# A change to a kernel

A Trainium2 kernel in raw Bass. Each change is traced through the code before it is run; then its result is given, and at the end why.

## The inputs

From the reference program:

~~~python
kernel_name = 'mk_vit_tower_d2_tok_img256_r4_9b9c5b'
~~~

The reference program's inputs, by name, type and shape:

~~~text
x: float32 [64, 64, 64, 1]
L0_tok_p_w: float32 [32, 3]
L0_tok_p_b: float32 [32]
L0_tok_fw: float32 [4, 2, 32, 32, 12, 12, 2]
L0_tok_w1_w: float32 [4, 32, 32]
L0_tok_w1_b: float32 [4, 32]
L0_tok_w2_w: float32 [4, 32, 32]
L0_tok_w2_b: float32 [4, 32]
L0_tok_q1_w: float32 [4, 32]
L0_tok_q1_b: float32 [4]
L0_tok_q2_w: float32 [1, 4]
L0_tok_q2_b: float32 [1]
L0_attn_W_Q: float32 [64, 64]
L0_attn_W_K: float32 [64, 64]
L0_attn_W_V: float32 [64, 64]
L0_ffn_gate_w: float32 [64, 8]
L0_ffn_gate_b: float32 [8]
L0_ffn_W1: float32 [8, 64, 128]
L0_ffn_b1: float32 [8, 128]
L0_ffn_W2: float32 [8, 128, 64]
L0_ffn_b2: float32 [8, 64]
L1_attn_Wq: float32 [64, 64]
L1_attn_Wk: float32 [64, 64]
L1_attn_Wv: float32 [64, 64]
L1_attn_Wo: float32 [64, 64]
L1_ffn_router_w: float32 [8, 64]
L1_ffn_w1: float32 [8, 64, 64]
L1_ffn_b1: float32 [8, 64]
L1_ffn_w2: float32 [8, 64, 64]
L1_ffn_b2: float32 [8, 64]
~~~

## The kernel

This version passes the check below. Parts that the changes do not touch are left out, as marked.

~~~python
import concourse.bass as bass
from concourse import mybir
from contextlib import ExitStack
import numpy as np
B, S, C, L, M, MID = 64, 64, 32, 4, 12, 4
KX = 2 * M
NC_, BH, BQ = 8, 2, 4
CH = BH * BQ
NB = B // BQ
OG = 8
O4, Y32 = 4, 32
COLS = BQ * BH * S
SPEC = B * M
HALF = SPEC // 2
UNITS = NC_ * OG
def dft_constants():
    n = np.arange(S)
    kx = np.concatenate([np.arange(M), np.arange(S - M, S)])
    ky = np.arange(M)
    rt = np.sqrt(S)
    wx = 2 * np.pi * np.outer(kx, n) / S
    wy = 2 * np.pi * np.outer(ky, n) / S
# ... lines 23 to 69 left out
    for name, a, shape in (("inv_y", U_SCALE * inv_y, (128, 256)), ("fwd_y", F_SCALE * fwd_y, (128, 192))):
# ... lines 71 to 74 left out
T_SCALE, U_SCALE, F_SCALE, Q_SCALE = 4.0, 8.0, 8.0, 16.0
R_SCALE = T_SCALE * U_SCALE
G_SCALE = R_SCALE * F_SCALE
H_SCALE = R_SCALE * Q_SCALE
CREDIT = 8
def wait_apart(eng, sem, value, stood):
    eng.wait_ge(sem, value)
    eng.sem_inc(stood, 1)
def fno(nc, d, out):
    f32, f16 = mybir.dt.float32, mybir.dt.float16
    ALU, ACT = mybir.AluOpType, mybir.ActivationFunctionType
    ctx = ExitStack()
    with ctx:
        sb = lambda n, s, t=f32: ctx.enter_context(nc.sbuf_tensor(n, s, t))
        sem = lambda n: ctx.enter_context(nc.semaphore(n))
        bank = [ctx.enter_context(nc.psum_tensor(f"bank{i}", [128, 512], f32)) for i in range(8)]
        Yd = nc.dram_tensor("y_spectrum", (4, M, C, NB, M * BQ), f32, kind="Internal").ap()
        Sd = nc.dram_tensor("r_spectrum", (4, M, C, NB, M * BQ), f32, kind="Internal").ap()
# ... lines 93 to 95 left out
        inv_y = [sb(f"inv_y{i}", [128, 2, 128], f16) for i in "hl"]
        fwd_y = [sb(f"fwd_y{i}", [128, 2, 96], f16) for i in "hl"]
# ... lines 98 to 100 left out
        Sp = sb("S_spec", [128, M, NB, M, BQ])
        Wm = sb("W_modes", [128, M, M, 64])
        acc = sb("head_acc", [128, NC_, 2, COLS])
# ... lines 104 to 106 left out
        q_st = [sb(f"q_st{i}", [128, OG, 128], f16) for i in "hl"]
# ... lines 108 to 111 left out
        t1 = [sb(f"t1{i}", [128, 2, COLS], f16) for i in "hl"]
        r = [sb(f"r{i}", [128, 2, 2, COLS], f16) for i in "hl"]
        gs = sb("gs", [128, 2, BQ, 2, 48])
        ss = sb("ss", [96, 2, 16, M, BQ])
        tok = sb("tok", [128, 32, 64])
        q2s, q2b, q2c = sb("q2s_sb", [128, 1]), sb("q2b_sb", [128, 1]), sb("q2c", [128, Y32])
        ident = sb("ident", [128, 128])
# ... lines 119 to 123 left out
        grid_l, gl = yin_flat[0:3, 0:256], yin_flat[0:3, 256:512]
        pexp, p12, first_y = gs_flat[0:33, 0:128], gs_flat[0:33, 128:131], gs_flat[:, 136:184]
        grid_r, g2 = gs_flat[0:3, 192:256], gs_flat[:, 256:384]
        ld, ld_x = sem("constants_loaded"), sem("image_loaded")
        zero = sem("zeroed")
        pre = sem("first_spectrum_stored")
        p_pe, p_ev = sem("prologue_product"), sem("prologue_evacuated")
# ... lines 131 to 134 left out
        pe_mix, ev_a, ev_b = sem("modes_mixed"), sem("mixed_evac_g0"), sem("mixed_evac_g1")
# ... lines 136 to 148 left out
        LOADS_X = ["xT", "first_y", "fwd_x"]
        LOADS = ["inv_x", "inv_y_h", "inv_y_l", "fwd_y_h", "fwd_y_l", "eye", "sign", "q1a", "bias_s", "bias_1",
# ... lines 151 to 157 left out
        LOADED = 16 * len(LOADS)
# ... lines 159 to 235 left out
        @block.gpsimd
        def _(pool):
            def load_modes(l):
                for x in range(M):
                    pool.dma_start(Wm[:, x].rearrange("p k o -> p (k o)"),
                                   d["w_modes"][bass.ds(l * 128, 128), x * 768:(x + 1) * 768]).then_inc(wm_l[x], 16)
            def sign_modes(l):
                for x in range(M):
                    wait_apart(pool, wm_l[x], l * 16 + 16, stood)
                    w = Wm[:, x, :, 0:32]
                    nc.gpsimd.tensor_scalar(w, w, sign[:, 0:1], None, ALU.mult).then_inc(wm_s, 1)
            nc.gpsimd.memset(sd[:], 0.0).then_inc(zero, 1)
            nc.gpsimd.memset(Sp[:], 0.0).then_inc(zero, 1)
            load_modes(0)
            pool.wait_ge(ld, LOADED)
            with pool.Fori(0, L - 1) as l:
                sign_modes(l)
                pool.wait_ge(pe_mix, (l + 1) * 2 * M + CREDIT)
                pool.wait_ge(pe_t, l * UNITS + OG)
                load_modes(l + 1)
            sign_modes(L - 1)
        @block.tensor
        def _(pe):
            mm = nc.tensor.matmul
            for s in (pe_w2, pe_mix, pe_w1, pe_s, pe_u, pe_g, pe_q):
                pe.sem_inc(s, CREDIT)
            pe.wait_ge(ld_x, 16 * len(LOADS_X))
            for t in range(32):
                c, bq = t // 4, t % 4
# ... lines 265 to 270 left out
            last.then_inc(p_pe, 1)
            pe.wait_ge(ld, LOADED)
            mm(bank[3][:, 0:128], pexp, q1a[:], start=True, stop=True).then_inc(p_pe, 1)
            pe.wait_ge(p_ev, 4)
            mm(bank[4][0:3, 0:128], p12, q1a[:], start=True, stop=True).then_inc(p_pe, 1)
            pe.wait_ge(p_ev, 6)
            for h in range(2):
                last = mm(bank[5][:, 64 * h:64 * h + 64], gl[:, 128 * h:128 * h + 128], grid_r, start=True, stop=True)
            last.then_inc(p_pe, 1)
            for i in range(2 * NC_):
                c, h = i // 2, i % 2
                pe.wait_ge(p_ev, 7 + i - 1 if i >= 2 else 7)
                mm(bank[(6, 2)[i % 2]][:], kb[:, 256 * (c % 2) + 128 * h:256 * (c % 2) + 128 * h + 128], xT[:, (c // 2) * COLS:(c // 2 + 1) * COLS], start=True, stop=True).then_inc(p_pe, 1)
            with pe.Fori(0, L) as l:
                U = l * UNITS
# ... lines 286 to 367 left out
                def s_product(u, og):
                    pe.wait_ge(ev_g, u + 1 + CREDIT)
                    pe.wait_ge(ev_s, u + CREDIT)
                    for k in range(2):
                        last = mm(bank[6][0:96, 0:192], fwd_x[:, k], gs[:, og % 2, :, k, :], start=(k == 0), stop=(k == 1))
                    last.then_inc(pe_s, 1)
# ... lines 374 to 396 left out
                g_product(e - 1, 7)
                s_product(e - 2, 6)
                s_product(e - 1, 7)
            pe.wait_ge(q2_d, 1)
            for i in range(NC_ // 2):
                pe.wait_ge(relu_d, 2 * i + 2)
                for j in range(4):
                    last = mm(bank[i][32 * j:32 * j + 32, :], q2c[:], acc[:, 2 * i + j // 2, j % 2, :], start=True, stop=True)
                last.then_inc(pe_f, 1)
            for i in range(NC_ // 2):
                pe.wait_ge(ev_f, i + 1)
                for bq in range(BQ):
                    last = nc.tensor.transpose(bank[4 + i][:, 128 * bq:128 * bq + 128], head[:, i, 128 * bq:128 * bq + 128], ident[:])
                last.then_inc(pe_f, 1)
        @block.scalar
        def _(act):
            cp = ACT.Copy
            for s in (ev_a, ev_th, ev_rh, ev_g):
                act.sem_inc(s, CREDIT)
            act.wait_ge(p_pe, 1)
            for i in range(2):
                nc.scalar.activation(g0.rearrange("p t r k -> p (t r k)")[:, i * 384:(i + 1) * 384], bank[i][:, 0:384], cp).then_inc(p_ev, 1)
            with act.Fori(0, L) as l:
                U = l * UNITS
                for i in range(2):
                    act.wait_ge(ev_qt, l * 2 + i + 1)
                    nc.scalar.activation(q_st[0][:, 4 * i:4 * i + 4].rearrange("p a b -> p (a b)"), q_tmp[:].rearrange("p a b -> p (a b)"), cp).then_inc(ev_qh, 1)
                for x in range(M):
                    for h in range(2):
                        act.wait_ge(pe_mix, l * 2 * M + 2 * x + h + 1 + CREDIT)
                        act.wait_ge(pe_w1, l * 2 * M + 2 * x + h - 1 + CREDIT)
                        nc.scalar.activation(ym[0:64, h].rearrange("p k b -> p (k b)"), bank[h][0:64, 0:HALF], cp).then_inc(ev_a, 1)
                def t1_high(u, og):
                    act.wait_ge(pe_t, u + 1)
                    act.wait_ge(pe_u, 2 * u - 2 + CREDIT)
                    nc.scalar.activation(t1[0][0:112, og % 2], bank[7][0:112, :], cp).then_inc(ev_th, 1)
                def r_high(u, og):
                    for h in range(2):
                        act.wait_ge(pe_u, 2 * u + h + 1 + CREDIT)
                        if h == 0:
                            act.wait_ge(pe_g, u - 1 + CREDIT)
                        nc.scalar.activation(r[0][:, og % 2, h], bank[1 + h][:], ACT.Relu).then_inc(ev_rh, 1)
                def g_copy(u, og):
                    act.wait_ge(pe_g, u + 1 + CREDIT)
                    act.wait_ge(pe_s, u - 1 + CREDIT)
                    nc.scalar.activation(gs[:, og % 2].rearrange("p a b c -> p (a b c)"), bank[5][:, 0:384], cp).then_inc(ev_g, 1)
                def slot(c, s, first):
                    u = U + c * OG + s
                    t1_high(u, s)
                    if not first or s >= 1:
                        r_high(u - 1, (s - 1) % OG)
                    if not first or s >= 2:
                        g_copy(u - 2, (s - 2) % OG)
                for s in range(OG):
                    slot(0, s, True)
                with act.Fori(1, NC_) as c:
                    for s in range(OG):
                        slot(c, s, False)
                e = U + UNITS
                r_high(e - 1, 7)
                g_copy(e - 2, 6)
                g_copy(e - 1, 7)
            for c in range(NC_):
                act.wait_ge(ev_q, (L - 1) * NC_ + c + 1 + CREDIT)
                v = acc[:, c].rearrange("p h n -> p (h n)")
                nc.scalar.activation(v, v, ACT.Relu).then_inc(relu_d, 1)
        @block.vector
        def _(dve):
            V = nc.vector
# ... lines 466 to 493 left out
            with dve.Fori(0, L) as l:
                U = l * UNITS
# ... lines 496 to 543 left out
                def s_copy(u, og, c_last):
                    dve.wait_ge(pe_s, u + 1 + CREDIT)
                    if og % 4 == 0:
                        dve.wait_ge(s_out[og // 4], l * NC_ * 32 + c_last * 32 + CREDIT)
                    V.tensor_copy(ss[:, og // 4, (og % 4) * 4:(og % 4) * 4 + 4].rearrange("p o k q -> p q (o k)"),
                                  bank[6][0:96, 0:192].rearrange("p (q n) -> p q n", q=BQ)).then_inc(ev_s, 1)
                def q_add(c):
                    dve.wait_ge(pe_q, l * NC_ + c + 1 + CREDIT)
                    for h in range(2):
                        v = acc[:, bass.ds(c, 1), h].rearrange("p c n -> p (c n)") if not isinstance(c, int) else acc[:, c, h]
                        last = V.tensor_tensor(v, v, bank[3 + h][:], ALU.add)
                    last.then_inc(ev_q, 1)
# ... lines 556 to 572 left out
                q_add(NC_ - 1)
                s_copy(e - 2, 6, NC_ - 1)
                s_copy(e - 1, 7, NC_ - 1)
            for i in range(NC_ // 2):
                dve.wait_ge(pe_f, i + 1)
                V.tensor_scalar(head[:, i], bank[i][:], q2b[:, 0:1], None, ALU.add).then_inc(ev_f, 1)
            for i in range(NC_ // 2):
                dve.wait_ge(pe_f, NC_ // 2 + i + 1)
                V.tensor_copy(tok[:, 8 * i:8 * i + 8].rearrange("p (c q) y -> p q c y", c=2),
                              bank[4 + i][:].rearrange("p (q c y) -> p q c y", q=BQ, c=2)).then_inc(ev_f, 1)
        all_images.__exit__(None, None, None)
        tokens(nc, d, tok, Sp[:].rearrange("p x b k q -> p (x b k q)"), Wm[:].rearrange("p x k o -> p (x k o)"),
               acc[:].rearrange("p c h n -> p (c h n)"), ident, bank, sb, sem, out)
D, E, G_TILES, STEPS = 64, 8, 4, 4
GT = G_TILES * 128
HID = 4
GAMMA, THETA, EPS, MIN_SUM = 0.96875, 10000.0, 1e-5, 1e-12
def token_constants():
# ... lines 591 to 601 left out
    return {"rope_cos": f(np.tile(cos, (2, 1))), "rope_sin": f(np.tile(sin, (2, 1))),
            "mask0": f(side(decay)), "mask1": f(side(causal)), "ident": f(np.eye(128))}
W64 = {"wqk0": 128, "wqks0": 128, "wv0": 64, "gate_w0": E, "w1_0": E * 128, "wqk1": 128, "gate_w1": E, "w1_1": E * D}
W64_AT = {n: sum(list(W64.values())[:k]) for k, n in enumerate(W64)}
W64_N = sum(W64.values())
def tokens(nc, d, tok, area_a, area_b, area_c, ident, bank, sb, sem, out):
    f32, f16 = mybir.dt.float32, mybir.dt.float16
    ALU, ACT, X_AXIS = mybir.AluOpType, mybir.ActivationFunctionType, mybir.AxisListType.X
    used = [0]
    def view(area, n, p=128):
        a = area[0:p, used[0]:used[0] + n]
        used[0] += n
        return a
    two = lambda a: a.rearrange("p (j n) -> p j n", j=2)
    x = view(area_a, 512).rearrange("p (j t d) -> p j t d", j=2, t=G_TILES)
    v = two(view(area_a, 1024))
    rope_a, rope_b = two(view(area_a, 1024)), two(view(area_a, 1024))
    q_t, k_t = two(view(area_a, 1024, 64)), two(view(area_a, 1024, 64))
    att = two(view(area_a, 1024))
    w64 = view(area_a, W64_N)
    used[0] = 0
    prod = view(area_b, 2048).rearrange("p (t n) -> p t n", t=G_TILES)
    stats = view(area_b, 48).rearrange("p (t n) -> p t n", t=8)
    mv = view(area_b, 16).rearrange("p (t n) -> p t n", t=8)
    rstd, var_eps = view(area_b, 8), view(area_b, 8)
    gate, prob, top, wgt = (view(area_b, 256).rearrange("p (t e) -> p t e", e=E) for _ in range(4))
    row_max, row_sum = view(area_b, 32), view(area_b, 32)
    mixed = view(area_b, 256)
    xs = view(area_b, 2048).bitcast(f16)
    b2f = view(area_b, 1024, 1)
    used[0] = 0
    hid = view(area_c, HID * GT).rearrange("p (j n) -> p j n", j=HID)
    hid_h, hid_l = (view(area_c, HID * GT // 2).bitcast(f16).rearrange("p (j n) -> p j n", j=HID) for _ in "hl")
    hid_bank = [bank[b] for b in (0, 1, 6, 7)]
    minus_half = sb("minus_half", [128, 8])
    w64_h, w64_l = sb("w64_h", [128, W64_N], f16), sb("w64_l", [128, W64_N], f16)
    w2_h = [sb(f"w2_h{n}", [128, 512], f16) for n in range(2)]
    w2_l = [sb(f"w2_l{n}", [128, 512], f16) for n in range(2)]
    wvo_h, wvo_l = sb("wvo_h", [128, D], f16), sb("wvo_l", [128, D], f16)
    b2hl = sb("b2hl", [33, 2, E * D], f16)
    ones = sb("ones33", [33, 128], f16)
    names = {"rope_cos": [128, D], "rope_sin": [128, D], "mask0": [128, 128], "mask1": [128, 128],
             "wv1_l": [64, 128], "wo1": [64, D], "gate_b": [128, E], "b1_0": [128, E], "b1_1": [128, E // 2]}
    c = {n: sb("c_" + n, shape) for n, shape in names.items()}
    w2f = [att[:, 0], att[:, 1]]
    loaded, wvo_p, split = sem("token_constants_loaded"), sem("wvo_product"), sem("weights_split")
    LOADED = 16 * (len(names) + 4)
    s = {}
    for kind, n in (("attn", 2), ("gatein", 2), ("moe", 2)):
        for i in range(n):
# ... lines 652 to 658 left out
    def group(a, i, j):
        return a[:, bass.ds(i * 8 + 4 * j, 4)]
    def w(n, half, a=0, b=None):
        at = W64_AT[n]
        return (w64_h, w64_l)[half][:, at + a:at + (W64[n] if b is None else b)]
    def steps(eng, first, body):
        first()
        with eng.Fori(0, STEPS - 1) as i:
            body(i, False)
        body(STEPS - 1, True)
    with nc.Block() as block:
        @block.sync
        def _(sp):
            for n in names:
                sp.dma_start(c[n][:], d[n]).then_inc(loaded, 16)
            sp.dma_start(w64, d["w64"]).then_inc(loaded, 16)
            for n in range(2):
                sp.dma_start(w2f[n], d[f"w2_{n}"]).then_inc(loaded, 16)
            sp.dma_start(b2f, d["b2"]).then_inc(loaded, 16)
            with sp.Fori(0, STEPS) as i:
                for j in range(2):
                    sp.wait_ge(s["moe1"]["h"], i * 2 + j + 1)
                    for bh in range(BH):
                        sp.dma_start(out[bass.ds(i * 4 + 2 * j + bh, 1)].rearrange("a q x y -> x (a q) y"),
                                     tok[64 * bh:64 * bh + 64, bass.ds(i * 8 + 4 * j, 4)]).then_inc(done, 16)
            sp.wait_ge(done, 16 * 4 * STEPS)
        @block.tensor
        def _(pe):
            mm = nc.tensor.matmul
            pe.wait_ge(loaded, LOADED)
            mm(bank[7][:, 0:D], c["wv1_l"][:], c["wo1"][:], start=True, stop=True).then_inc(wvo_p, 1)
            def transposes(m, i):
                for j in range(2):
                    wait_apart(pe, m["x"], i * 2 + j + 1, stood)
# ... lines 693 to 697 left out
            def with_tokens(o, w_h, w_l, cols):
                mm(o, w_h, cols, start=True, stop=False)
                return mm(o, w_l, cols, start=False, stop=True)
            def attention(n):
                m = s[f"attn{n}"]
                def body(i, last_step):
                    for j in range(2):
                        cols = xs[:, bass.ds(i * 1024 + 512 * j, 512)]
                        pe.wait_ge(m["xl"], i * 2 + j + 1)
                        last = with_tokens(bank[2 + j][:], w(f"wqk{n}", 0), w(f"wqk{n}", 1), cols)
                        if n == 0:
                            last = with_tokens(bank[4 + j][:], w("wqks0", 0), w("wqks0", 1), cols)
                        last.then_inc(m["qk"], 1)
                        for t in range(G_TILES):
                            tile = xs[:, bass.ds(i * 1024 + 512 * j + 128 * t, 128)]
                            o = bank[6 + j][:, t * D:(t + 1) * D]
                            mm(o, tile, w("wv0", 0) if n == 0 else wvo_h[:], start=True, stop=False)
                            last = mm(o, tile, w("wv0", 1) if n == 0 else wvo_l[:], start=False, stop=True)
                        last.then_inc(m["v"], 1)
                    if not last_step:
                        transposes(m, i + 1)
                    for j in range(2):
                        pe.wait_ge(m["q"], i * 2 + j + 1)
                        pe.wait_ge(m["k"], i * 2 + j + 1)
                        for t in range(G_TILES):
                            k = slice(t * 128, (t + 1) * 128)
                            last = mm(bank[4 + j][:, k], k_t[:, j, k], q_t[:, j, k], start=True, stop=True)
                        last.then_inc(m["sc"], 1)
                    for j in range(2):
                        pe.wait_ge(m["att"], i * 2 + j + 1)
                        pe.wait_ge(m["vc"], i * 2 + j + 1)
                        for t in range(G_TILES):
                            k = slice(t * 128, (t + 1) * 128)
                            last = mm(bank[2 + j][:, k], att[:, j, k], v[:, j, k], start=True, stop=True)
                        last.then_inc(m["ctx"], 1)
                    pe.wait_ge(m["h"], i * 2 + 2)
                steps(pe, lambda: transposes(m, 0), body)
            def gate_inputs(n):
                m = s[f"gatein{n}"]
                def body(i, last_step):
                    if not last_step:
                        transposes(m, i + 1)
                    for j in range(2):
                        pe.wait_ge(m["xl"], i * 2 + j + 1)
                        for t in range(G_TILES):
                            tile = xs[:, bass.ds(i * 1024 + 512 * j + 128 * t, 128)]
                            o = bank[2 + j][:, t * E:(t + 1) * E]
                            mm(o, tile, w(f"gate_w{n}", 0), start=True, stop=False)
                            last = mm(o, tile, w(f"gate_w{n}", 1), start=False, stop=True)
                        last.then_inc(m["lg"], 1)
                    pe.wait_ge(m["lgc"], i * 2 + 2)
                steps(pe, lambda: transposes(m, 0), body)
            def experts(n):
                m = s[f"moe{n}"]
                H = E if n == 0 else E // 2
                W = D if n == 0 else 128
                pe.sem_inc(m["y"], CREDIT)
                def hidden(i, k):
                    pe.wait_ge(m["high"], i * 2 * H + k - HID + 1 + CREDIT)
                    e = k % H
                    w_h, w_l = (w(f"w1_{n}", half, e * 128, (e + 1) * 128) for half in range(2))
                    with_tokens(hid_bank[k % HID][:], w_h, w_l, xs[:, bass.ds(i * 1024 + GT * (k // H), GT)]).then_inc(m["hid"], 1)
                def first():
                    for k in range(HID - 1):
                        hidden(0, k)
                def body(i, last_step):
                    for k in range(2 * H):
                        j, e = k // H, k % H
                        if k + HID - 1 < 2 * H:
                            hidden(i, k + HID - 1)
                        elif not last_step:
                            hidden(i + 1, k + HID - 1 - 2 * H)
                        if e == 0:
                            for t in range(G_TILES):
                                pe.wait_ge(m["free"], i * 8 + j * 4 + t + 1 - 4 + CREDIT)
                                mm(bank[2 + t][:], ones[:], b2hl[:, n], start=True, stop=False)
                        pe.wait_ge(m["low"], i * 2 * H + k + 1)
                        for t in range(G_TILES):
                            o = bank[2 + t][:, e * W:(e + 1) * W]
                            for a, b in ((hid_h, w2_h), (hid_h, w2_l), (hid_l, w2_h)):
                                last = mm(o, a[:, k % HID, t * 128:(t + 1) * 128], b[n][:, e * W:(e + 1) * W], start=False, stop=(e == H - 1 and a is hid_l))
                        last.then_inc(m["y"], 1)
                steps(pe, first, body)
            pe.wait_ge(split, 7)
            attention(0)
            gate_inputs(0)
            experts(0)
# ... lines 785 to 788 left out
        def _(act):
            cp = ACT.Copy
            def high(m, i):
                for j in range(2):
                    act.wait_ge(m["tr"], i * 2 + j + 1 + CREDIT)
                    nc.scalar.activation(xs[0:64, bass.ds(i * 1024 + 512 * j, 512)], bank[j][0:64, :], cp).then_inc(m["xh"], 1)
            def attention(n):
                m = s[f"attn{n}"]
                def body(i, last_step):
                    for j in range(2):
                        act.wait_ge(m["v"], i * 2 + j + 1)
                        nc.scalar.activation(v[:, j].rearrange("p (t a d) -> p t a d", t=G_TILES, a=2),
                                             bank[6 + j][:, 0:256].rearrange("p (t d) -> p t d", t=G_TILES)[:, :, None, :].broadcast_to((128, G_TILES, 2, D)), cp).then_inc(m["vc"], 1)
                    if not last_step:
                        high(m, i + 1)
                steps(act, lambda: high(m, 0), body)
            def gate_inputs(n):
                m = s[f"gatein{n}"]
                with act.Fori(0, STEPS) as i:
                    high(m, i)
            def experts(n):
                m = s[f"moe{n}"]
                H = E if n == 0 else E // 2
                act.sem_inc(m["high"], CREDIT)
                act.wait_ge(shifted, n + 1)
                p2 = prob.rearrange("p t e -> p (t e)")
                nc.scalar.activation(p2, p2, ACT.Exp).then_inc(exp_s, 1)
                with act.Fori(0, STEPS) as i:
                    for k in range(2 * H):
                        act.wait_ge(m["hid"], i * 2 * H + k + 1)
                        act.wait_ge(m["y"], i * 2 * H + k - HID + 1 + CREDIT)
                        bias = c[f"b1_{n}"][:, k % H:k % H + 1]
                        nc.scalar.activation(hid[:, k % HID], hid_bank[k % HID][:], ACT.Gelu, bias=bias)
                        nc.scalar.activation(hid_h[:, k % HID], hid_bank[k % HID][:], ACT.Gelu, bias=bias).then_inc(m["high"], 1)
            act.wait_ge(loaded, LOADED)
            nc.scalar.activation(w64_h[:], w64, cp).then_inc(split, 1)
            for n in range(2):
                nc.scalar.activation(w2_h[n][:], w2f[n], cp).then_inc(split, 1)
            attention(0)
            gate_inputs(0)
            experts(0)
            attention(1)
            gate_inputs(1)
            experts(1)
        @block.gpsimd
        def _(pool):
            def deviations(m, i):
                pool.wait_ge(m["var"], i + 1)
                nc.gpsimd.tensor_tensor(rstd, var_eps, minus_half[:], ALU.pow).then_inc(m["rstd"], 1)
            def attention(n):
                m = s[f"attn{n}"]
                def body(i, last_step):
                    if not last_step:
                        deviations(m, i + 1)
                    if n == 0:
                        for j in range(2):
                            pool.wait_ge(m["rope_t"], i * 2 + j + 1)
                            nc.gpsimd.tensor_tensor(q_t[:, j], rope_a[0:64, j], rope_b[0:64, j], ALU.add).then_inc(m["q"], 1)
                steps(pool, lambda: deviations(m, 0), body)
            for n in range(2):
                attention(n)
                with pool.Fori(0, STEPS) as i:
                    deviations(s[f"gatein{n}"], i)
        @block.vector
        def _(dve):
            V = nc.vector
            def layernorm(m, i):
                for t in range(2 * G_TILES):
                    V.bn_stats(stats[:, t], tok[:, bass.ds(i * 8 + t, 1)].rearrange("p a d -> p (a d)")).then_inc(m["bn"], 1)
                wait_apart(dve, m["bn"], i * 16 + 8, stood)
                for t in range(2 * G_TILES):
                    V.bn_aggr(mv[:, t], stats[:, t]).then_inc(m["bn"], 1)
                dve.wait_ge(m["bn"], i * 16 + 16)
                V.tensor_scalar(var_eps, mv[:, :, 1], EPS, None, ALU.add).then_inc(m["var"], 1)
                dve.wait_ge(m["rstd"], i + 1)
                for j in range(2):
                    dve.wait_ge(m["tr"], i * 2 + j - 1 + CREDIT)
                    for t in range(G_TILES):
                        k = j * G_TILES + t
                        last = V.tensor_scalar(x[:, j, t], tok[:, bass.ds(i * 8 + k, 1)].rearrange("p a d -> p (a d)"),
                                               mv[:, k, 0:1], rstd[:, k:k + 1], ALU.subtract, ALU.mult)
                    last.then_inc(m["x"], 1)
            def low(m, i):
                for j in range(2):
                    dve.wait_ge(m["xh"], i * 2 + j + 1)
                    cols = bass.ds(i * 1024 + 512 * j, 512)
                    V.tensor_tensor(xs[64:128, cols], bank[j][0:64, :], xs[0:64, cols], ALU.subtract).then_inc(m["xl"], 1)
            def attention(n):
                m = s[f"attn{n}"]
                dve.sem_inc(m["tr"], CREDIT)
                def first():
                    layernorm(m, 0)
                    low(m, 0)
                def body(i, last_step):
                    if not last_step:
                        layernorm(m, i + 1)
                    for j in range(2):
                        dve.wait_ge(m["qk"], i * 2 + j + 1)
                        if n == 0:
                            for dst, b, table in ((rope_a, 2, "rope_cos"), (rope_b, 4, "rope_sin")):
                                last = V.tensor_tensor(dst[:, j].rearrange("p (b x) -> p b x", x=S), bank[b + j][:].rearrange("p (b x) -> p b x", x=S),
                                                       c[table][:, None, :].broadcast_to((128, 8, S)), ALU.mult)
                            last.then_inc(m["rope_t"], 1)
                            dve.wait_ge(m["rope_t"], i * 2 + j + 1)
                            V.tensor_tensor(k_t[:, j], rope_a[64:128, j], rope_b[64:128, j], ALU.add).then_inc(m["k"], 1)
                        else:
                            V.tensor_copy(q_t[:, j], bank[2 + j][0:64, :]).then_inc(m["q"], 1)
                            V.tensor_copy(k_t[:, j], bank[2 + j][64:128, :]).then_inc(m["k"], 1)
                    if not last_step:
                        low(m, i + 1)
                    for j in range(2):
                        dve.wait_ge(m["sc"], i * 2 + j + 1)
                        sc = bank[4 + j][:].rearrange("p (t n) -> p t n", t=G_TILES)
                        mask = c[f"mask{n}"][:, None, :].broadcast_to((128, G_TILES, 128))
                        o = att[:, j].rearrange("p (t n) -> p t n", t=G_TILES)
                        if n == 0:
                            V.tensor_tensor(o, sc, mask, ALU.mult).then_inc(m["att"], 1)
                        else:
                            V.scalar_tensor_tensor(o, sc, 0.0, mask, ALU.max, ALU.mult).then_inc(m["att"], 1)
                    for j in range(2):
                        dve.wait_ge(m["ctx"], i * 2 + j + 1)
                        h = group(tok, i, j)
                        V.tensor_tensor(h, h, bank[2 + j][:].rearrange("p (t n) -> p t n", t=G_TILES)[:, :, 0:D], ALU.add).then_inc(m["h"], 1)
                steps(dve, first, body)
            def gate_inputs(n):
                m = s[f"gatein{n}"]
                dve.sem_inc(m["tr"], CREDIT)
                def first():
                    layernorm(m, 0)
                def body(i, last_step):
                    if n == 1:
                        for j in range(2):
                            h = group(tok, i, j)
                            dve.wait_ge(m["x"], i * 2 + j + 1)
                            V.tensor_tensor(h, h, x[:, j], ALU.add).then_inc(m["res"], 1)
                    low(m, i)
                    if not last_step:
                        layernorm(m, i + 1)
                    for j in range(2):
                        dve.wait_ge(m["lg"], i * 2 + j + 1)
                        lg = bank[2 + j][:, 0:32].rearrange("p (t e) -> p t e", e=E)
                        if n == 0:
                            V.tensor_tensor(group(gate, i, j), lg, c["gate_b"][:, None, :].broadcast_to((128, G_TILES, E)), ALU.add).then_inc(m["lgc"], 1)
                        else:
                            V.tensor_copy(group(gate, i, j), lg).then_inc(m["lgc"], 1)
                steps(dve, first, body)
            def top_two(n):
                wide = lambda a: a[:, :, None].broadcast_to((128, 32, E))
                def step(ins):
                    gate_count[0] += 1
                    ins.then_inc(gate_s, 1)
                    dve.wait_ge(gate_s, gate_count[0])
                step(V.tensor_reduce(row_max, gate, X_AXIS, ALU.max))
                V.tensor_tensor(prob, gate, wide(row_max), ALU.subtract).then_inc(shifted, 1)
                dve.wait_ge(exp_s, n + 1)
                step(V.tensor_reduce(row_sum, prob, X_AXIS, ALU.add))
# ... lines 945 to 956 left out
            def experts(n):
                m = s[f"moe{n}"]
                H = E if n == 0 else E // 2
                dve.sem_inc(m["free"], CREDIT)
                with dve.Fori(0, STEPS) as i:
                    for k in range(2 * H):
                        j = k // H
                        dve.wait_ge(m["high"], i * 2 * H + k + 1 + CREDIT)
                        V.tensor_tensor(hid_l[:, k % HID], hid[:, k % HID], hid_h[:, k % HID], ALU.subtract).then_inc(m["low"], 1)
                        if k % H == 1 and k > H:
                            combine(n, i, 0)
                    combine(n, i, 1)
            def combine(n, i, j):
                m = s[f"moe{n}"]
                H = E if n == 0 else E // 2
                dve.wait_ge(m["y"], i * 2 * H + (j + 1) * H + CREDIT)
                for t in range(G_TILES):
                    wt = wgt[:, bass.ds(i * 8 + 4 * j + t, 1)].rearrange("p a e -> p (a e)")
                    V.tensor_tensor(prod[:, t].rearrange("p (e d) -> p e d", e=E), bank[2 + t][:].rearrange("p (e d) -> p e d", e=E),
                                    wt[:, :, None].broadcast_to((128, E, D)), ALU.mult).then_inc(m["free"], 1)
                dve.wait_ge(m["free"], i * 8 + 4 * j + 4 + CREDIT)
                V.tensor_reduce(mixed.rearrange("p (t d) -> p t d", t=G_TILES), prod.rearrange("p t (e d) -> p t d e", e=E), X_AXIS, ALU.add).then_inc(m["mix"], 1)
                dve.wait_ge(m["mix"], i * 2 + j + 1)
                h = group(tok, i, j)
                V.tensor_tensor(h, h, mixed.rearrange("p (t d) -> p t d", t=G_TILES), ALU.add).then_inc(m["h"], 1)
            V.memset(minus_half[:], -0.5)
            V.memset(w64_l[64:128], 0.0)
            V.memset(wvo_l[64:128], 0.0)
            V.memset(b2hl[:].rearrange("p a n -> p (a n)"), 0.0).then_inc(split, 1)
            V.memset(ones[:], 1.0)
            dve.wait_ge(split, 4)
            V.tensor_tensor(w64_l[0:64], w64[0:64], w64_h[0:64], ALU.subtract)
            for n in range(2):
                V.tensor_tensor(w2_l[n][:], w2f[n], w2_h[n][:], ALU.subtract)
            V.tensor_copy(b2hl[0:1].rearrange("p a n -> p (a n)"), b2f).then_inc(split, 1)
            dve.wait_ge(wvo_p, 1)
            V.tensor_copy(wvo_h[:], bank[7][:, 0:D]).then_inc(split, 1)
            dve.wait_ge(split, 6)
            V.tensor_tensor(b2hl[32:33].rearrange("p a n -> p (a n)"), b2f, b2hl[0:1].rearrange("p a n -> p (a n)"), ALU.subtract)
            V.tensor_tensor(wvo_l[0:64], bank[7][0:64, 0:D], wvo_h[0:64], ALU.subtract).then_inc(split, 1)
            attention(0)
            dve.wait_ge(s["attn0"]["h"], 2 * STEPS)
            gate_inputs(0)
            dve.wait_ge(s["gatein0"]["lgc"], 2 * STEPS)
            top_two(0)
            experts(0)
            dve.wait_ge(s["moe0"]["h"], 2 * STEPS)
            attention(1)
            dve.wait_ge(s["attn1"]["h"], 2 * STEPS)
            gate_inputs(1)
            dve.wait_ge(s["gatein1"]["lgc"], 2 * STEPS)
            dve.wait_ge(s["gatein1"]["res"], 2 * STEPS)
            top_two(1)
            experts(1)
def token_layout(inp):
# ... lines 1012 to 1022 left out
    o["w64"] = f(np.tile(np.concatenate([parts[n] for n in W64], 1), (2, 1)))
    o["wv1_l"] = f(np.tile(g("L1_attn_Wv"), (1, 2)))
# ... lines 1025 to 1038 left out
    w1, b1, w2, b2 = inp["L0_tok_w1_w"], inp["L0_tok_w1_b"], inp["L0_tok_w2_w"], inp["L0_tok_w2_b"]
# ... lines 1040 to 1065 left out
def kernel(**inputs):
# ... lines 1067 to 1071 left out
    d = {n: nc.dram_tensor("in_" + n, a.shape, mybir.dt.from_np(a.dtype), kind="ExternalInput").ap() for n, a in arrays.items()}
    out = nc.dram_tensor("out", (B // BQ, BQ, S, S), mybir.dt.float32, kind="ExternalOutput").ap()
# ... lines 1074 to 1077 left out
~~~

## The check

Each version is built for the chip and then run in the instruction-level simulator with its race detector on. The run must end, and the outputs must be finite and agree with the reference within bounds. A version can fail by a data race, a semaphore race, a deadlock, NaN or inf, wrong values, a read of memory that it has not written, or a refusal by the build. The simulator fills memory that was never written with NaN and refuses most reads of bytes that still belong to an earlier tile. The race detector takes semaphore waits and drains, with what follows from them, as order. Queue order serves between TensorE's matmuls and transposes, except in the row-tile case below; on another engine it does not order a compute instruction's write after an earlier compute instruction's read, whatever the distance. It also counts as data races, when nothing orders them, two engines on one PSUM bank and 32-partition quadrant, reads included; two matmuls from different row tiles of one tiling mode into one bank and quadrant; and two Pool instructions in which different Q7 cores both read or both write the same 16 partitions, the cores being counted from each operand's start partition. A wait on an engine's compute instruction covers its earlier compute instructions. Most reads of SBUF or PSUM bytes last written under another tensor's name are refused, padding included.

## Change 1, to the kernel above

~~~diff
--- before.py
+++ after.py
@@ -1,6 +1,7 @@
 import concourse.bass as bass
 from concourse import mybir
 from contextlib import ExitStack
+from types import SimpleNamespace
 import numpy as np
 B, S, C, L, M, MID = 64, 64, 32, 4, 12, 4
 KX = 2 * M
@@ -124,6 +125,10 @@
         grid_l, gl = yin_flat[0:3, 0:256], yin_flat[0:3, 256:512]
         pexp, p12, first_y = gs_flat[0:33, 0:128], gs_flat[0:33, 128:131], gs_flat[:, 136:184]
         grid_r, g2 = gs_flat[0:3, 192:256], gs_flat[:, 256:384]
+        b = token_buffers(sb, Sp[:].rearrange("p x b k q -> p (x b k q)"), Wm[:].rearrange("p x k o -> p (x k o)"),
+                          acc[:].rearrange("p c h n -> p (c h n)"))
+        b_l, b_h, b_split = sem("token_constants_loaded"), sem("token_weights_high"), sem("token_weights_split")
+        wvo_p, wvo_h = sem("wvo_product"), sem("wvo_high")
         ld, ld_x = sem("constants_loaded"), sem("image_loaded")
         zero = sem("zeroed")
         pre = sem("first_spectrum_stored")
@@ -254,6 +259,26 @@
                 pool.wait_ge(pe_t, l * UNITS + OG)
                 load_modes(l + 1)
             sign_modes(L - 1)
+            pool.wait_ge(pe_mix, L * 2 * M + CREDIT)
+            for tile, n in b.loads:
+                pool.dma_start(tile, d[n]).then_inc(b_l, 16)
+            P = nc.gpsimd
+            P.memset(b.minus_half[:], -0.5)
+            P.memset(b.ones[:], 1.0)
+            P.memset(b.w64_l[64:128], 0.0)
+            P.memset(b.wvo_l[64:128], 0.0)
+            P.memset(b.b2hl[:].rearrange("p a n -> p (a n)"), 0.0).then_inc(b_h, 1)
+            pool.wait_ge(b_l, 16 * len(b.loads))
+            pool.wait_ge(b_h, 1)
+            b2_h, b2_l = (b.b2hl[k:k + 1].rearrange("p a n -> p (a n)") for k in (0, 32))
+            pairs = [(b.w2_h[n][:], b.w2_l[n][:], b.w2f[n]) for n in range(2)] + [(b2_h, b2_l, b.b2f)]
+            P.tensor_copy(b.w64_h[:], b.w64).then_inc(b_h, 1)
+            for high, _, whole in pairs:
+                P.tensor_copy(high, whole).then_inc(b_h, 1)
+            pool.wait_ge(b_h, 5)
+            P.tensor_tensor(b.w64_l[0:64], b.w64[0:64], b.w64_h[0:64], ALU.subtract).then_inc(b_split, 1)
+            for high, low, whole in pairs:
+                P.tensor_tensor(low, whole, high, ALU.subtract).then_inc(b_split, 1)
         @block.tensor
         def _(pe):
             mm = nc.tensor.matmul
@@ -397,6 +422,8 @@
                 g_product(e - 1, 7)
                 s_product(e - 2, 6)
                 s_product(e - 1, 7)
+            pe.wait_ge(b_l, 16 * len(b.loads))
+            mm(bank[7][:, 0:D], b.c["wv1_l"][:], b.c["wo1"][:], start=True, stop=True).then_inc(wvo_p, 1)
             pe.wait_ge(q2_d, 1)
             for i in range(NC_ // 2):
                 pe.wait_ge(relu_d, 2 * i + 2)
@@ -405,6 +432,8 @@
                 last.then_inc(pe_f, 1)
             for i in range(NC_ // 2):
                 pe.wait_ge(ev_f, i + 1)
+                if i == NC_ // 2 - 1:
+                    pe.wait_ge(wvo_h, 2)
                 for bq in range(BQ):
                     last = nc.tensor.transpose(bank[4 + i][:, 128 * bq:128 * bq + 128], head[:, i, 128 * bq:128 * bq + 128], ident[:])
                 last.then_inc(pe_f, 1)
@@ -573,6 +602,10 @@
                 q_add(NC_ - 1)
                 s_copy(e - 2, 6, NC_ - 1)
                 s_copy(e - 1, 7, NC_ - 1)
+            dve.wait_ge(wvo_p, 1)
+            V.tensor_copy(b.wvo_h[:], bank[7][:, 0:D]).then_inc(wvo_h, 1)
+            dve.wait_ge(wvo_h, 1)
+            V.tensor_tensor(b.wvo_l[0:64], bank[7][0:64, 0:D], b.wvo_h[0:64], ALU.subtract).then_inc(wvo_h, 1)
             for i in range(NC_ // 2):
                 dve.wait_ge(pe_f, i + 1)
                 V.tensor_scalar(head[:, i], bank[i][:], q2b[:, 0:1], None, ALU.add).then_inc(ev_f, 1)
@@ -581,8 +614,7 @@
                 V.tensor_copy(tok[:, 8 * i:8 * i + 8].rearrange("p (c q) y -> p q c y", c=2),
                               bank[4 + i][:].rearrange("p (q c y) -> p q c y", q=BQ, c=2)).then_inc(ev_f, 1)
         all_images.__exit__(None, None, None)
-        tokens(nc, d, tok, Sp[:].rearrange("p x b k q -> p (x b k q)"), Wm[:].rearrange("p x k o -> p (x k o)"),
-               acc[:].rearrange("p c h n -> p (c h n)"), ident, bank, sb, sem, out)
+        tokens(nc, d, tok, b, ident, bank, sem, out)
 D, E, G_TILES, STEPS = 64, 8, 4, 4
 GT = G_TILES * 128
 HID = 4
@@ -604,48 +636,55 @@
 W64 = {"wqk0": 128, "wqks0": 128, "wv0": 64, "gate_w0": E, "w1_0": E * 128, "wqk1": 128, "gate_w1": E, "w1_1": E * D}
 W64_AT = {n: sum(list(W64.values())[:k]) for k, n in enumerate(W64)}
 W64_N = sum(W64.values())
-def tokens(nc, d, tok, area_a, area_b, area_c, ident, bank, sb, sem, out):
+def token_buffers(sb, area_a, area_b, area_c):
     f32, f16 = mybir.dt.float32, mybir.dt.float16
-    ALU, ACT, X_AXIS = mybir.AluOpType, mybir.ActivationFunctionType, mybir.AxisListType.X
     used = [0]
     def view(area, n, p=128):
         a = area[0:p, used[0]:used[0] + n]
         used[0] += n
         return a
     two = lambda a: a.rearrange("p (j n) -> p j n", j=2)
-    x = view(area_a, 512).rearrange("p (j t d) -> p j t d", j=2, t=G_TILES)
-    v = two(view(area_a, 1024))
-    rope_a, rope_b = two(view(area_a, 1024)), two(view(area_a, 1024))
-    q_t, k_t = two(view(area_a, 1024, 64)), two(view(area_a, 1024, 64))
-    att = two(view(area_a, 1024))
-    w64 = view(area_a, W64_N)
+    b = SimpleNamespace()
+    b.x = view(area_a, 512).rearrange("p (j t d) -> p j t d", j=2, t=G_TILES)
+    b.v = two(view(area_a, 1024))
+    b.rope_a, b.rope_b = two(view(area_a, 1024)), two(view(area_a, 1024))
+    b.q_t, b.k_t = two(view(area_a, 1024, 64)), two(view(area_a, 1024, 64))
+    b.att = two(view(area_a, 1024))
+    b.w64 = view(area_a, W64_N)
     used[0] = 0
-    prod = view(area_b, 2048).rearrange("p (t n) -> p t n", t=G_TILES)
-    stats = view(area_b, 48).rearrange("p (t n) -> p t n", t=8)
-    mv = view(area_b, 16).rearrange("p (t n) -> p t n", t=8)
-    rstd, var_eps = view(area_b, 8), view(area_b, 8)
-    gate, prob, top, wgt = (view(area_b, 256).rearrange("p (t e) -> p t e", e=E) for _ in range(4))
-    row_max, row_sum = view(area_b, 32), view(area_b, 32)
-    mixed = view(area_b, 256)
-    xs = view(area_b, 2048).bitcast(f16)
-    b2f = view(area_b, 1024, 1)
+    b.prod = view(area_b, 2048).rearrange("p (t n) -> p t n", t=G_TILES)
+    b.stats = view(area_b, 48).rearrange("p (t n) -> p t n", t=8)
+    b.mv = view(area_b, 64).rearrange("p (t n) -> p t n", t=32)
+    b.rstd, b.var_eps = view(area_b, 32), view(area_b, 32)
+    b.gate, b.prob, b.top, b.wgt = (view(area_b, 256).rearrange("p (t e) -> p t e", e=E) for _ in range(4))
+    b.row_max, b.row_sum = view(area_b, 32), view(area_b, 32)
+    b.mixed = view(area_b, 256)
+    b.xs = view(area_b, 2048).bitcast(f16)
+    b.b2f = view(area_b, 1024, 1)
+    b.w2f = [view(area_b, 512), view(area_b, 512)]
     used[0] = 0
-    hid = view(area_c, HID * GT).rearrange("p (j n) -> p j n", j=HID)
-    hid_h, hid_l = (view(area_c, HID * GT // 2).bitcast(f16).rearrange("p (j n) -> p j n", j=HID) for _ in "hl")
-    hid_bank = [bank[b] for b in (0, 1, 6, 7)]
-    minus_half = sb("minus_half", [128, 8])
-    w64_h, w64_l = sb("w64_h", [128, W64_N], f16), sb("w64_l", [128, W64_N], f16)
-    w2_h = [sb(f"w2_h{n}", [128, 512], f16) for n in range(2)]
-    w2_l = [sb(f"w2_l{n}", [128, 512], f16) for n in range(2)]
-    wvo_h, wvo_l = sb("wvo_h", [128, D], f16), sb("wvo_l", [128, D], f16)
-    b2hl = sb("b2hl", [33, 2, E * D], f16)
-    ones = sb("ones33", [33, 128], f16)
+    b.hid = view(area_c, HID * GT).rearrange("p (j n) -> p j n", j=HID)
+    b.hid_h, b.hid_l = (view(area_c, HID * GT // 2).bitcast(f16).rearrange("p (j n) -> p j n", j=HID) for _ in "hl")
+    b.minus_half = sb("minus_half", [128, 32])
+    b.w64_h, b.w64_l = sb("w64_h", [128, W64_N], f16), sb("w64_l", [128, W64_N], f16)
+    b.w2_h = [sb(f"w2_h{n}", [128, 512], f16) for n in range(2)]
+    b.w2_l = [sb(f"w2_l{n}", [128, 512], f16) for n in range(2)]
+    b.wvo_h, b.wvo_l = sb("wvo_h", [128, D], f16), sb("wvo_l", [128, D], f16)
+    b.b2hl = sb("b2hl", [33, 2, E * D], f16)
+    b.ones = sb("ones33", [33, 128], f16)
     names = {"rope_cos": [128, D], "rope_sin": [128, D], "mask0": [128, 128], "mask1": [128, 128],
              "wv1_l": [64, 128], "wo1": [64, D], "gate_b": [128, E], "b1_0": [128, E], "b1_1": [128, E // 2]}
-    c = {n: sb("c_" + n, shape) for n, shape in names.items()}
-    w2f = [att[:, 0], att[:, 1]]
-    loaded, wvo_p, split = sem("token_constants_loaded"), sem("wvo_product"), sem("weights_split")
-    LOADED = 16 * (len(names) + 4)
+    b.c = {n: sb("c_" + n, shape) for n, shape in names.items()}
+    b.loads = [(b.c[n][:], n) for n in names] + [(b.w64, "w64"), (b.w2f[0], "w2_0"), (b.w2f[1], "w2_1"), (b.b2f, "b2")]
+    return b
+def tokens(nc, d, tok, b, ident, bank, sem, out):
+    ALU, ACT, X_AXIS = mybir.AluOpType, mybir.ActivationFunctionType, mybir.AxisListType.X
+    x, v, rope_a, rope_b, q_t, k_t, att = b.x, b.v, b.rope_a, b.rope_b, b.q_t, b.k_t, b.att
+    prod, stats, mv, rstd, var_eps = b.prod, b.stats, b.mv, b.rstd, b.var_eps
+    gate, prob, top, wgt, row_max, row_sum, mixed = b.gate, b.prob, b.top, b.wgt, b.row_max, b.row_sum, b.mixed
+    xs, hid, hid_h, hid_l, minus_half, c = b.xs, b.hid, b.hid_h, b.hid_l, b.minus_half, b.c
+    w64_h, w64_l, w2_h, w2_l, wvo_h, wvo_l, b2hl, ones = b.w64_h, b.w64_l, b.w2_h, b.w2_l, b.wvo_h, b.wvo_l, b.b2hl, b.ones
+    hid_bank = [bank[k] for k in (0, 1, 6, 7)]
     s = {}
     for kind, n in (("attn", 2), ("gatein", 2), ("moe", 2)):
         for i in range(n):
@@ -669,12 +708,6 @@
     with nc.Block() as block:
         @block.sync
         def _(sp):
-            for n in names:
-                sp.dma_start(c[n][:], d[n]).then_inc(loaded, 16)
-            sp.dma_start(w64, d["w64"]).then_inc(loaded, 16)
-            for n in range(2):
-                sp.dma_start(w2f[n], d[f"w2_{n}"]).then_inc(loaded, 16)
-            sp.dma_start(b2f, d["b2"]).then_inc(loaded, 16)
             with sp.Fori(0, STEPS) as i:
                 for j in range(2):
                     sp.wait_ge(s["moe1"]["h"], i * 2 + j + 1)
@@ -685,8 +718,6 @@
         @block.tensor
         def _(pe):
             mm = nc.tensor.matmul
-            pe.wait_ge(loaded, LOADED)
-            mm(bank[7][:, 0:D], c["wv1_l"][:], c["wo1"][:], start=True, stop=True).then_inc(wvo_p, 1)
             def transposes(m, i):
                 for j in range(2):
                     wait_apart(pe, m["x"], i * 2 + j + 1, stood)
@@ -778,7 +809,6 @@
                                 last = mm(o, a[:, k % HID, t * 128:(t + 1) * 128], b[n][:, e * W:(e + 1) * W], start=False, stop=(e == H - 1 and a is hid_l))
                         last.then_inc(m["y"], 1)
                 steps(pe, first, body)
-            pe.wait_ge(split, 7)
             attention(0)
             gate_inputs(0)
             experts(0)
@@ -820,10 +850,6 @@
                         bias = c[f"b1_{n}"][:, k % H:k % H + 1]
                         nc.scalar.activation(hid[:, k % HID], hid_bank[k % HID][:], ACT.Gelu, bias=bias)
                         nc.scalar.activation(hid_h[:, k % HID], hid_bank[k % HID][:], ACT.Gelu, bias=bias).then_inc(m["high"], 1)
-            act.wait_ge(loaded, LOADED)
-            nc.scalar.activation(w64_h[:], w64, cp).then_inc(split, 1)
-            for n in range(2):
-                nc.scalar.activation(w2_h[n][:], w2f[n], cp).then_inc(split, 1)
             attention(0)
             gate_inputs(0)
             experts(0)
@@ -832,41 +858,33 @@
             experts(1)
         @block.gpsimd
         def _(pool):
-            def deviations(m, i):
-                pool.wait_ge(m["var"], i + 1)
-                nc.gpsimd.tensor_tensor(rstd, var_eps, minus_half[:], ALU.pow).then_inc(m["rstd"], 1)
-            def attention(n):
-                m = s[f"attn{n}"]
-                def body(i, last_step):
-                    if not last_step:
-                        deviations(m, i + 1)
-                    if n == 0:
-                        for j in range(2):
-                            pool.wait_ge(m["rope_t"], i * 2 + j + 1)
-                            nc.gpsimd.tensor_tensor(q_t[:, j], rope_a[0:64, j], rope_b[0:64, j], ALU.add).then_inc(m["q"], 1)
-                steps(pool, lambda: deviations(m, 0), body)
-            for n in range(2):
-                attention(n)
-                with pool.Fori(0, STEPS) as i:
-                    deviations(s[f"gatein{n}"], i)
+            for phase in ("attn0", "gatein0", "attn1", "gatein1"):
+                pool.wait_ge(s[phase]["var"], 1)
+                nc.gpsimd.tensor_tensor(rstd, var_eps, minus_half[:], ALU.pow).then_inc(s[phase]["rstd"], 1)
+                if phase == "attn0":
+                    for k in range(2 * STEPS):
+                        pool.wait_ge(s[phase]["rope_t"], k + 1)
+                        nc.gpsimd.tensor_tensor(q_t[:, k % 2], rope_a[0:64, k % 2], rope_b[0:64, k % 2], ALU.add).then_inc(s[phase]["q"], 1)
         @block.vector
         def _(dve):
             V = nc.vector
-            def layernorm(m, i):
+            def statistics(m, i):
                 for t in range(2 * G_TILES):
                     V.bn_stats(stats[:, t], tok[:, bass.ds(i * 8 + t, 1)].rearrange("p a d -> p (a d)")).then_inc(m["bn"], 1)
                 wait_apart(dve, m["bn"], i * 16 + 8, stood)
                 for t in range(2 * G_TILES):
-                    V.bn_aggr(mv[:, t], stats[:, t]).then_inc(m["bn"], 1)
-                dve.wait_ge(m["bn"], i * 16 + 16)
+                    V.bn_aggr(mv[:, bass.ds(i * 8 + t, 1)].rearrange("p a n -> p (a n)"), stats[:, t]).then_inc(m["bn"], 1)
+            def deviations(m):
+                dve.wait_ge(m["bn"], STEPS * 16)
                 V.tensor_scalar(var_eps, mv[:, :, 1], EPS, None, ALU.add).then_inc(m["var"], 1)
-                dve.wait_ge(m["rstd"], i + 1)
+                dve.wait_ge(m["rstd"], 1)
+            def layernorm(m, i):
                 for j in range(2):
                     dve.wait_ge(m["tr"], i * 2 + j - 1 + CREDIT)
                     for t in range(G_TILES):
-                        k = j * G_TILES + t
-                        last = V.tensor_scalar(x[:, j, t], tok[:, bass.ds(i * 8 + k, 1)].rearrange("p a d -> p (a d)"),
-                                               mv[:, k, 0:1], rstd[:, k:k + 1], ALU.subtract, ALU.mult)
+                        one = lambda a: a[:, bass.ds(i * 8 + j * G_TILES + t, 1)]
+                        last = V.tensor_scalar(x[:, j, t], one(tok).rearrange("p a d -> p (a d)"),
+                                               one(mv)[:, :, 0], one(rstd), ALU.subtract, ALU.mult)
                     last.then_inc(m["x"], 1)
             def low(m, i):
                 for j in range(2):
@@ -877,6 +895,7 @@
                 m = s[f"attn{n}"]
                 dve.sem_inc(m["tr"], CREDIT)
                 def first():
+                    deviations(m)
                     layernorm(m, 0)
                     low(m, 0)
                 def body(i, last_step):
@@ -909,11 +928,14 @@
                         dve.wait_ge(m["ctx"], i * 2 + j + 1)
                         h = group(tok, i, j)
                         V.tensor_tensor(h, h, bank[2 + j][:].rearrange("p (t n) -> p t n", t=G_TILES)[:, :, 0:D], ALU.add).then_inc(m["h"], 1)
+                    dve.wait_ge(m["h"], i * 2 + 2)
+                    statistics(s[f"gatein{n}"], i)
                 steps(dve, first, body)
             def gate_inputs(n):
                 m = s[f"gatein{n}"]
                 dve.sem_inc(m["tr"], CREDIT)
                 def first():
+                    deviations(m)
                     layernorm(m, 0)
                 def body(i, last_step):
                     if n == 1:
@@ -966,6 +988,9 @@
                         if k % H == 1 and k > H:
                             combine(n, i, 0)
                     combine(n, i, 1)
+                    if n == 0:
+                        dve.wait_ge(m["h"], i * 2 + 2)
+                        statistics(s["attn1"], i)
             def combine(n, i, j):
                 m = s[f"moe{n}"]
                 H = E if n == 0 else E // 2
@@ -979,21 +1004,8 @@
                 dve.wait_ge(m["mix"], i * 2 + j + 1)
                 h = group(tok, i, j)
                 V.tensor_tensor(h, h, mixed.rearrange("p (t d) -> p t d", t=G_TILES), ALU.add).then_inc(m["h"], 1)
-            V.memset(minus_half[:], -0.5)
-            V.memset(w64_l[64:128], 0.0)
-            V.memset(wvo_l[64:128], 0.0)
-            V.memset(b2hl[:].rearrange("p a n -> p (a n)"), 0.0).then_inc(split, 1)
-            V.memset(ones[:], 1.0)
-            dve.wait_ge(split, 4)
-            V.tensor_tensor(w64_l[0:64], w64[0:64], w64_h[0:64], ALU.subtract)
-            for n in range(2):
-                V.tensor_tensor(w2_l[n][:], w2f[n], w2_h[n][:], ALU.subtract)
-            V.tensor_copy(b2hl[0:1].rearrange("p a n -> p (a n)"), b2f).then_inc(split, 1)
-            dve.wait_ge(wvo_p, 1)
-            V.tensor_copy(wvo_h[:], bank[7][:, 0:D]).then_inc(split, 1)
-            dve.wait_ge(split, 6)
-            V.tensor_tensor(b2hl[32:33].rearrange("p a n -> p (a n)"), b2f, b2hl[0:1].rearrange("p a n -> p (a n)"), ALU.subtract)
-            V.tensor_tensor(wvo_l[0:64], bank[7][0:64, 0:D], wvo_h[0:64], ALU.subtract).then_inc(split, 1)
+            for i in range(STEPS):
+                statistics(s["attn0"], i)
             attention(0)
             dve.wait_ge(s["attn0"]["h"], 2 * STEPS)
             gate_inputs(0)
~~~

### Trace

1. The diff, hunk by hunk.
- Import of `SimpleNamespace`.
- `token_buffers` is called inside `fno`; new semaphores `b_l`, `b_h`, `b_split`, `wvo_p`, `wvo_h`.
- Pool tail: 13 DMA loads into `b.c`, `Sp` (`w64`), `Wm` (`w2f`, `b2f`); five memsets; four copies; four subtracts.
- PE tail: matmul into `bank[7][:, 0:D]`; wait `wvo_h` ≥ 2 before the transposes into `bank[7]`.
- DVE tail: writes `b.wvo_h`, `b.wvo_l[0:64]` from `bank[7]`.
- Buffers: `mv` 16→64 floats, `rstd`, `var_eps`, `minus_half` 8→32; `w2f` moves from `att` into `area_b`.
- Token block: loads, the `wvo` matmul, the splits and all waits on `loaded`, `split` go.
- Pool `deviations` runs once a phase; DVE `layernorm` splits into `statistics`, `deviations`, `layernorm`; `statistics` is called four times in a row for `attn0` and at the end of each body for later phases.

2. Do the Pool loads overwrite `Sp` or `Wm` while in use? They wait `pe_mix` ≥ 4·2·12 + 8 = 104, the last mix. In the passing code `load_modes(l + 1)` into `Wm` has a second wait, `pool.wait_ge(pe_t, l * UNITS + OG)`; the new tail has no counterpart (it would be 3·64 + 8 = 200). `w64` lies at floats 6656..9032 of `Sp` (row 12·16·12·4 = 9216; W64_N = 128+128+64+8+1024+128+8+512 = 2000, so the end is 8656, correcting 9032). In `Wm`, `b2f` starts at 2048+48+64+32+32+1024+32+32+256+2048 = 5616, and `w2f` covers 6640..7664 of 9216. The readers and the later writers of `Sp` and the other users of `Wm` are in left-out lines, so this stays open and carries no verdict.

3. Is `bank[7]` free for the new matmul? Its printed reader is ACT `t1_high`: `activation(t1[0][0:112, og % 2], bank[7][0:112, :], cp)`. The last call is u = 255. PE's `s_product(e - 1, 7)` waits `ev_g` ≥ 255+1+8 = 264, raised by `g_copy(e - 1, 7)`, which follows `t1_high(255)` on ACT; a wait on an engine's compute instruction covers its earlier compute instructions. The DVE reader `t1_low` is left out. The printed reader is ordered.

4. `bank[7]` afterwards. DVE reads it after `wvo_p` ≥ 1; the copy raises `wvo_h` to 1, the subtract to 2. The head matmuls use `bank[0..3]`. Transposes go to `bank[4 + i]`; at i = 3 that is bank 7, and `pe.wait_ge(wvo_h, 2)` stands in front. `pe.wait_ge(wvo_h, 2)` closes it.

5. `b_l`: 9 names + 4 = 13 loads, 208; both waiters ask for 208, the full count, which only all loads reach. `b_h`: 1 from the memset, waited before the copies are issued; four copies give 5; `pool.wait_ge(b_h, 5)` precedes the subtracts. The `b_h` ≥ 1 wait covers the earlier memsets. Counts agree.

6. `wvo_l`: Pool writes partitions 64..127, DVE writes 0..63; disjoint bytes. The token-block readers of the split weights lost `pe.wait_ge(split, 7)`, and `b_split` is never waited on; they depend on the end of the first block, the same boundary that hands `tok` across, whose draining of Pool is builder behaviour not printed.

7. Pool neighbours and Q7 cores. The Trainium skill, GPSIMD Engine Reference, states that consecutive Pool instructions are no barrier between cores. With cores counted from each operand's start: `memset(w64_l[64:128])` uses cores 0..3 on partitions 64..127 and `tensor_tensor(w64_l[0:64])` cores 0..3 on 0..63, with two waits between. The memset of `minus_half` (start 0) writes partitions 64..79 with core 4, while `memset(w64_l[64:128])` writes partitions 64..79 with core 0, with no wait between. Likewise the subtract into `w2_l[1]` writes partitions 32..47 with core 2, and the next subtract into `b2_l` (start 32) writes partition 32 with core 0, with no wait. By the check's rule on different cores both writing the same 16 partitions, these pairs qualify as races if the rule goes by partitions; they are different tensors, so the finding is possible, not certain. The subtract `low=b2_l` has both inputs starting at partition 0, which is legal; no Pool operand is in PSUM.

8. `statistics` for `attn0`, trips 0..3 back to back on DVE.
- i = 0: eight `bn_stats` write `stats[:, 0..7]`, `bn` 1..8; `wait_apart` at 8; eight `bn_aggr` read `stats[:, t]`, `bn` 9..16.
- i = 1: eight `bn_stats` write `stats[:, 0..7]` at once; the next wait is `bn` ≥ 24, after these writes.
- i = 2, 3: waits at 40 and 56, same shape; final value 64.
Is the write of `stats[:, t]` in trip 1 ordered after the read in trip 0? The old code had `dve.wait_ge(m["bn"], i * 16 + 16)` after the `bn_aggr` loop; it is removed, and its replacement `dve.wait_ge(m["bn"], STEPS * 16)` stands only in `deviations`, after all four trips. Between the last `bn_aggr` of trip 0 (reads `stats[:, 7]`) and the first `bn_stats` of trip 1 there is no wait or drain, and `stats` is not indexed by i. The check states that queue order on an engine other than TensorE does not order a write after an earlier read at any distance. This is a write-after-read race on `stats`, three times, on every schedule.

9. Later `statistics` calls. In `attention` body i, `dve.wait_ge(m["h"], i * 2 + 2)` waits on DVE adds that follow the previous trip's `bn_aggr`, so it covers them; the same holds in `experts(0)`. First calls: for `gatein0`, `deviations(attn0)` waited 64 before. These close.

10. `mv`, `rstd`, `var_eps` reuse. `statistics(gatein, i)` overwrites `mv[8i..8i+7]`, last read by `layernorm(m, i)` and `deviations`, both earlier on DVE than the `h` adds waited on; `layernorm(m, i + 1)` reads slots 8(i+1).., still untouched. `rstd` is rewritten by Pool after `var` ≥ 1 of the next phase, a DVE instruction later than every `layernorm` read. `var_eps` is rewritten after the earlier `rstd` wait. `tok` groups are read after their `h` add; for `attn1` the statistics follow both `combine` calls. Ordered, and the values match the old code.

11. Liveness and shapes. `bn` reaches 64 per phase; `var`, `rstd` 1; `rope_t` 8 with k % 2 = j. PE waits `b_l`, which needs only `pe_mix` 104 and `sign_modes`; no cycle. `var_eps` [128, 32] against `mv[:, :, 1]` [128, 32] agrees. SBUF grows by 96 bytes, and the allocation moves earlier, before `all_images` exits; the total cannot be formed from the printed lines, so a refusal for space is not excluded.

12. Weighing. The race on `stats` in step 8 is certain from printed lines. The Pool core pairs of step 7 and the `Sp`/`Wm` loads of step 2 would come earlier and are of the same class. A build refusal for space rests on unseen lines. The forecast is a data race.

Verdict before the run: it fails with a data race (chance of passing: 4 in 100).

### Result

The version failed with a data race.

~~~text
RaceCondition: Serialization hazard (Pool instruction with Q7 core 4 writing SBUF partitions 64-79 then Pool instruction with Q7 core 0 writing SBUF partitions 64-79): the earlier instruction is Pool instruction #119 and engine Pool is only synchronized with Pool instructions through #105 when the current instruction issues; two Q7 cores both reading, or both writing, the same 16 SBUF partitions at the same time can corrupt data and hang the Pool engine (seen on trn2 hardware). Make the Pool engine wait for the earlier instruction's completion before it issues the current one.
Earlier instruction:
I-836 :  PL Memset out=[dt.float32@minus_half_set:[[32, 128], [1, 32]]] mode=Const constant=3204448256 
Current instruction:
I-838 :  PL Memset out=[dt.float16@w64_l_set+128000:[[2000, 64], [1, 2000]]] mode=Const constant=0 
~~~

## Trying a fix

Step 7 found it: `minus_half` (Pool #119, core 4) and `w64_l[64:128]` (core 0) write partitions 64-79, synchronized only through #105. A completion wait is owed there and before `b2_l`. Step 8's `stats` reuse and `gatein1`'s `x` reuse lost waits too.

~~~diff
--- before.py
+++ after.py
@@ -265,10 +265,11 @@
             P = nc.gpsimd
             P.memset(b.minus_half[:], -0.5)
-            P.memset(b.ones[:], 1.0)
+            P.memset(b.ones[:], 1.0).then_inc(b_h, 1)
+            pool.wait_ge(b_h, 1)
             P.memset(b.w64_l[64:128], 0.0)
             P.memset(b.wvo_l[64:128], 0.0)
             P.memset(b.b2hl[:].rearrange("p a n -> p (a n)"), 0.0).then_inc(b_h, 1)
             pool.wait_ge(b_l, 16 * len(b.loads))
-            pool.wait_ge(b_h, 1)
+            pool.wait_ge(b_h, 2)
             b2_h, b2_l = (b.b2hl[k:k + 1].rearrange("p a n -> p (a n)") for k in (0, 32))
             pairs = [(b.w2_h[n][:], b.w2_l[n][:], b.w2f[n]) for n in range(2)] + [(b2_h, b2_l, b.b2f)]
@@ -276,7 +277,8 @@
             for high, _, whole in pairs:
                 P.tensor_copy(high, whole).then_inc(b_h, 1)
-            pool.wait_ge(b_h, 5)
+            pool.wait_ge(b_h, 6)
             P.tensor_tensor(b.w64_l[0:64], b.w64[0:64], b.w64_h[0:64], ALU.subtract).then_inc(b_split, 1)
-            for high, low, whole in pairs:
+            for k, (high, low, whole) in enumerate(pairs):
+                pool.wait_ge(b_split, k + 1)
                 P.tensor_tensor(low, whole, high, ALU.subtract).then_inc(b_split, 1)
         @block.tensor
@@ -945,4 +947,6 @@
                             V.tensor_tensor(h, h, x[:, j], ALU.add).then_inc(m["res"], 1)
                     low(m, i)
+                    if n == 1:
+                        dve.wait_ge(m["res"], i * 2 + 2)
                     if not last_step:
                         layernorm(m, i + 1)
@@ -1007,4 +1011,5 @@
             for i in range(STEPS):
                 statistics(s["attn0"], i)
+                dve.wait_ge(s["attn0"]["bn"], (i + 1) * 16)
             attention(0)
             dve.wait_ge(s["attn0"]["h"], 2 * STEPS)
~~~

`b_h` now counts 1 after `ones`, 2 after `b2hl`, 6 after the copies; `b_split` reaches 3 before `b2_l`. `bn` 16 to 64 orders the `stats` reuse, and `res` orders the residual reads before `x` is rewritten. Each wait names increments issued earlier on its own engine, so no deadlock follows. Left-out users of `Sp` and `Wm`, and another hidden lost wait, remain the risk; a pass is likely. Chance of passing: 77 in 100.

The patched version passed the check.

The pass confirms that the patched waits suffice; nothing was run on a chip. The `b_h` wait and `b_split` ≥ 3 order the cross-core pairs, which cures the fault and gives up some overlap between Pool instructions. The `b_split` waits for 1 and 2 add order that is not needed, and the last `bn` wait repeats the wait for 64 that `deviations` makes next. The `bn` and `res` hunks follow from the code, but no run tested either alone.

## Why change 1 failed

The deciding rule comes from the check and the message: two Pool instructions whose different cores both write the same 16 partitions need a completion wait or an explicit drain between them, even on different tensors. In the passing kernel these memsets were `V.memset` on VectorE, where no Q7 cores are involved. The message reports corruption and hangs seen on trn2 hardware, and the Trainium skill, GPSIMD Engine Reference, confirms that consecutive Pool instructions are no barrier between cores.

The trace in hindsight. Step 12 ranked the `stats` race of step 8 as certain, but the run stopped at a pair that step 7 had named and rated "possible, not certain" because the tensors differ; the rule goes by cores and partitions, whatever the tensors. Step 7 also miscounted the waits between the `w64_l` memset and its subtract: there are three, one on `b_l` and two on `b_h`. No message reported the `stats` race. Steps 9 and 10 passed over the reuse of `x` in `gatein1`: the old `bn` and `rstd` waits also stood between the residual adds that read `x[:, 0]` and `x[:, 1]` and the next writes of `x`, and the change removed them from that place. Settled: the build found space, and the patched version passes with the single `pe_mix` wait before the loads. Steps 2 and 3 rested on left-out lines, and step 6 on builder behaviour not printed.

To carry over. When memsets, copies or subtracts move from VectorE to GpSimd, compare the start partitions of unsynchronized Pool instructions: operands that are both read or both written by different cores, counted from their start partitions, over a shared 16-partition block need a completion wait or an explicit drain between them, even on different tensors.
